# Gated windowed cross-attention and a capacity-limited top-2 mixture-of-experts layer

A Trainium2 kernel in raw Bass, and a series of changes to it. Each change is traced through the code, then its result is given.

The kernel runs three blocks in turn: `attention_block` works through pairs of sequences and writes `x1_d` and `xn2_d` to DRAM, `routing_block` turns router logits into slots and weights, and `expert_block` dispatches tokens, runs the experts and collects their rows. In `expert_block` every engine walks the same steps; at step u a stage with lag L handles unit u - L, and units share buffers of two to four slots. The tensor engine fills the PSUM banks `DS`, `GU` and `EO`, the scalar engine applies Silu and makes the rounded halves such as `h_hi`, and the vector engine makes the remainders such as `h_lo`, so that products are sums of split matmuls. Nothing but counted semaphores, such as `gu_done`, `hid_done` and `h_lo_done`, orders the engines: a stage waits for its producer's count, mostly n + 1, and a slot is rewritten behind a count that shows, directly or through an earlier wait, the previous user's readers done.

## The inputs

The reference program's inputs, by name, type and shape:

~~~text
x: float32 [128, 128, 256]
ctx_1024: float32 [128, 128, 256]
g_xattn: float32 [1]
g_ffn: float32 [1]
L0_xattn_wq: float32 [256, 256]
L0_xattn_wk: float32 [256, 256]
L0_xattn_wv: float32 [256, 256]
L0_xattn_wo_w: float32 [256, 256]
L0_xattn_wo_b: float32 [256]
L0_ffn_w_router: float32 [256, 16]
L0_ffn_w_fc: float32 [16, 256, 128]
L0_ffn_w_gate: float32 [16, 256, 128]
L0_ffn_w_proj: float32 [16, 128, 256]
~~~

## The kernel

This version passes the check below. Parts that the changes do not touch are left out, as marked.

~~~python
from contextlib import ExitStack
import numpy as np
import concourse.bass as bass
from concourse import mybir
F32 = mybir.dt.float32
F32R = mybir.dt.float32r
BF16 = mybir.dt.bfloat16
I32 = mybir.dt.int32
ALU = mybir.AluOpType
ACT = mybir.ActivationFunctionType
AX_X = mybir.AxisListType.X
P = 128
SEQS, SEQ, DIM = 128, 128, 256
HEADS = 16
DK = DIM // HEADS
WINDOW = 64
KC = DIM // P
PAIRS = SEQS // 2
UNITS = 8
EXPERTS, TOPK, HID = 16, 2, 128
CAP = TOPK * SEQ // EXPERTS
SLOTS = EXPERTS * CAP
GROUP = P // CAP
GROUPS = SEQS // GROUP
EPS = 1e-5
FAR = float(2.0 ** 100)
EARLY = SEQS - 4
QB = SEQ // 32
def wait_for(eng, sem, value):
    if isinstance(value, int) and value <= 0:
        return
    eng.wait_ge(sem, value)
class Pair:
    def __init__(self, i, c):
        self.i, self.c = i, c
    def __add__(self, d):
        return Pair(self.i, self.c + d)
    def __sub__(self, d):
        return Pair(self.i, self.c - d)
    @property
    def n(self):
        return self.i * 2 + self.c
    @property
    def par(self):
        return self.c % 2
    @property
    def half(self):
        return self.i + self.c // 2
    @property
    def beyond(self):
        return self.i * 2 + self.c - PAIRS if isinstance(self.i, int) else -1
    @property
    def real(self):
        return not isinstance(self.i, int) or 0 <= self.i * 2 + self.c < PAIRS
    def landed(self):
        return (self.half + 1) * 16
def attention_block(nc, ctx, T, D):
    def sb(name, shape, dt=F32):
        return ctx.enter_context(nc.sbuf_tensor(name, shape, dt))
    def pb(name):
        return ctx.enter_context(nc.psum_tensor(name, [P, 512], F32))
    def sem(name):
        return ctx.enter_context(nc.semaphore(name))
# ... lines 64 to 77 left out
    own = sb("own_sb", [P, 4 * QB])
    ident = sb("ident_sb", [P, P])
    ident_b = sb("ident_b", [P, P], BF16)
    ones = sb("ones_r", [P, P], F32R)
# ... lines 82 to 126 left out
    ST = [pb(f"ST{i}") for i in range(4)]
    PO = pb("PO")
    F0, F1, F2 = pb("F0"), pb("F1"), pb("F2")
    names = ("consts_in wproj_in w_split gate_tanh setup_dve setup_pool tb_done "
             "ln_stats ln_aggr rstd_done off_done ve_done xn_done xb_done "
# ... lines 132 to 136 left out
             "x2t_done x2t_copied rt_done lt_copied lg_done logits_done "
             "dve_passed pe_passed pool_passed soft_step soft_exp").split()
    M = {n: sem(n) for n in names}
    x_in = [sem("x_in0"), sem("x_in1")]
# ... lines 141 to 144 left out
    def seq(n, b):
        return n.n * 2 + b
# ... lines 147 to 156 left out
    def _(sp):
        for k, name in enumerate(("wq", "wk", "wv", "wo")):
            sp.dma_start(stage[:, k], D[name].rearrange("(k p) e -> p k e", p=P)).then_inc(M["wproj_in"], 16)
        for dst, name in ((cos, "cos"), (sin, "sin"), (band_f, "band"), (qmask, "qmask"), (ident, "ident"),
                          (own, "own")):
            sp.dma_start(dst[:], D[name]).then_inc(M["consts_in"], 16)
# ... lines 163 to 165 left out
        sp.dma_start(gates[:, 1:2], D["g_ffn"].partition_broadcast(P)).then_inc(M["consts_in"], 16)
        half = EXPERTS * 2 * HID
        flat = T["w_in"][:]
        expert_weights = [(flat[:, k * half:(k + 1) * half].rearrange("p (e f n) -> p e f n", e=EXPERTS, f=2)[:, :, f],
                           D[name][:, k * P:(k + 1) * P].rearrange("e c n -> c e n"))
                          for k in range(KC) for f, name in enumerate(("w_gate", "w_fc"))]
        expert_weights.append((flat[:, KC * half:].rearrange("p (e n) -> p e n", e=EXPERTS),
                               D["w_proj"].rearrange("e h c -> h e c")))
        def step(s):
            n = s + 4
            if n.real:
                wait_for(sp, M["xn_done"], (n - 1).n)
                sp.dma_start(x_in_sb[:, n.par], D["x"][bass.ds(n.n * 2, 2)].rearrange("b t c -> t b c")) \
                    .then_inc(x_in[n.par], 16)
            n = s + 3
            if n.real:
                wait_for(sp, M["ct_lo_done"], (n - 1).n)
                sp.dma_start(c_in_sb[:, n.par:n.par + 1].rearrange("p o k b t -> p o (k b t)"),
                             D["ctx_t"][bass.ds(n.n, 1)].rearrange("o p f -> p o f")).then_inc(c_in[n.par], 16)
            n = s
            if n.real:
                wait_for(sp, M["xb_done"], (n - 1).n)
                sp.dma_start(xr_sb[:, n.par], D["x"][bass.ds(n.n * 2, 2)].rearrange("b t c -> t b c")) \
                    .then_inc(xr_in[n.par], 16)
            if s.beyond == -4:
                sp.dma_start(T["rev"][:], D["rev"]).then_inc(T["tables_in"], 16)
                sp.dma_start(T["before_f"][:], D["before"]).then_inc(T["tables_in"], 16)
            if isinstance(s.i, int) and 0 <= s.c - (PAIRS - 4) < len(expert_weights):
                dst, src = expert_weights[s.c - (PAIRS - 4)]
                sp.wait_ge(M["w_split"], 2)
                sp.dma_start(dst, src).then_inc(T["w_landed"], 16)
            n = s - 2
            if n.real:
                sp.wait_ge(M["x1_done"], (n + 1).n)
                sp.dma_start(D["x1_d"][:, bass.ds(n.n * 2, 2)], x1[:, n.par]).then_inc(x1_out[n.par], 16)
                sp.wait_ge(M["xn2_done"], (n + 1).n)
                sp.dma_start(D["xn2_d"][:, bass.ds(n.n * 2, 2)], xn2[:, n.par]).then_inc(xn2_out[n.par], 16)
# ... lines 203 to 265 left out
        def step(s):
            if (s - 2).real:
                scale_of_norm2(s - 2)
            if (s + 2).real:
                scale_of_norm(s + 2)
            if (s - 1).real:
                residual(s - 1)
            if (s + 1).real:
                rotate(s + 1, "k")
                rotate(s + 1, "q")
                query_rest(s + 1)
                key_rest(s + 1)
            if (s + 2).real:
                context_rest(s + 2)
        run(pool, step)
    @block.scalar
    def _(act):
        act.wait_ge(M["consts_in"], 16 * 10)
        act.activation(gates[:, 2:4], gates[:, 0:2], ACT.Tanh).then_inc(M["gate_tanh"], 1)
        act.wait_ge(M["wproj_in"], 64)
        act.activation(w_hi[:].rearrange("p a k e -> p (a k e)"), stage.rearrange("p a k e -> p (a k e)"), ACT.Copy) \
            .then_inc(M["w_split"], 1)
        def exp_unit(n, b, i):
            act.wait_ge(M["shifted"], seq(n, b) * 4 + i + 1)
            wait_for(act, M["pv_done"], (seq(n, b) - 2) * 4 + i + 1)
            act.activation(probs_t[:, b, i].rearrange("p j q -> p (j q)"), ST[i][:], ACT.Exp) \
                .then_inc(M["probs_done"], 1)
        def copy_out_t(n, b):
            act.wait_ge(M["pv_done"], seq(n, b) * 4 + 4)
            wait_for(act, M["o2_done"], seq(n, b) - 1)
            act.activation(out_t[:, b].rearrange("p i q -> p (i q)"), PO[:], ACT.Copy).then_inc(M["ot_copied"], 1)
        def input_head(n):
            wait_for(act, M["qt_done"], n.n)
            act.wait_ge(M["tx_done"], (n + 1).n)
            act.activation(xt_hi[:].rearrange("p k b t -> p (k b t)"), F0[:], ACT.Copy).then_inc(M["xt_hi_done"], 1)
        def context_head(n):
            wait_for(act, M["v_done"], n.n)
            act.wait_ge(c_in[n.par], n.landed())
            act.activation(ct_hi[:].rearrange("p k b t -> p (k b t)"),
                           c_in_sb[:, n.par].rearrange("p k b t -> p (k b t)"), ACT.Copy).then_inc(M["ct_hi_done"], 1)
        def copy_normed2_t(n):
            act.wait_ge(M["x2t_done"], (n + 1).n)
            wait_for(act, M["rt_done"], n.n)
            act.activation(x2t[:].rearrange("p k b t -> p (k b t)"), F2[:], ACT.Copy).then_inc(M["x2t_copied"], 1)
        def copy_logits_t(n):
            act.wait_ge(M["rt_done"], (n + 1).n)
            wait_for(act, M["lg_done"], n.n)
            act.activation(lt_sb[:], F2[0:64, 0:SEQ], ACT.Copy).then_inc(M["lt_copied"], 1)
        def copy_values(n):
            act.wait_ge(M["v_done"], (n + 1).n)
            act.wait_ge(M["setup_pool"], 2)
            wait_for(act, M["pv_done"], (n - 1).n * 8)
            act.activation(v_aug[:, n.par, :, :, 0:DK].rearrange("p b h d -> p (b h) d"),
                           F0[:].rearrange("p (h d) -> p h d", d=DK), ACT.Copy).then_inc(M["v_ready"], 1)
        def attention_head(n):
            act.wait_ge(M["at_done"], (n + 1).n)
            wait_for(act, M["wo_done"], n.n)
            act.activation(at_hi[:].rearrange("p k b t -> p (k b t)"), F2[:], ACT.Copy).then_inc(M["at_hi_done"], 1)
        def key_head(n):
            wait_for(act, M["scores_done"], (n - 1).n * 8)
            act.wait_ge(M["k_rotated"], (n + 1).n)
            act.activation(k_hi[:, n.par].rearrange("p k b t -> p (k b t)"),
                           k_rot[:].rearrange("p k t -> p (k t)"), ACT.Copy).then_inc(M["k_hi_done"], 1)
        def query_head(n):
            act.wait_ge(M["q_rotated"], (n + 1).n)
            wait_for(act, M["q_rest_done"], n.n)
            act.activation(q_head[:].rearrange("p k t -> p (k t)"), q_rot[:].rearrange("p k t -> p (k t)"), ACT.Copy) \
                .then_inc(M["q_head_done"], 1)
        def masked_heads(n):
            wait_for(act, M["scores_done"], (n - 1).n * 8)
            act.wait_ge(M["q_head_done"], (n + 1).n)
            for e in range(2):
                last = act.activation(q_hi[:, n.par, :, :, e].rearrange("p k b t -> p (k b) t"),
                                      q_head[:].rearrange("p k (b t) -> p (k b) t", b=2).bitcast(F32),
                                      ACT.Copy, scale=qmask[:, e:e + 1])
            last.then_inc(M["q_hi_done"], 1)
        def masked_rests(n):
            act.wait_ge(M["q_rest_done"], (n + 1).n)
            for e in range(2):
                last = act.activation(q_lo[:, n.par, :, :, e].rearrange("p k b t -> p (k b) t"),
                                      q_rest[:].rearrange("p k (b t) -> p (k b) t", b=2),
                                      ACT.Copy, scale=qmask[:, e:e + 1])
            last.then_inc(M["q_lo_done"], 1)
        def normed(n):
# ... lines 350 to 362 left out
        def step(s):
            if (s - 1).real:
                copy_out_t(s - 1, 1)
            if (s + 2).real:
                normed(s + 2)
            if (s - 2).real:
                normed2(s - 2)
            if (s - 1).real:
                attention_head(s - 1)
            if s.real:
                for i in range(4):
                    exp_unit(s, 0, i)
                copy_out_t(s, 0)
            if (s - 2).real:
                copy_normed2_t(s - 2)
            if (s + 1).real:
                key_head(s + 1)
                query_head(s + 1)
                masked_heads(s + 1)
                copy_values(s + 1)
            if (s - 2).real:
                copy_logits_t(s - 2)
            if (s + 1).real:
                masked_rests(s + 1)
            if s.real:
                for i in range(4):
                    exp_unit(s, 1, i)
            if (s + 2).real:
                context_head(s + 2)
                input_head(s + 2)
            if s.beyond == 0:
                early = T["scaled"][:, 0:EARLY].rearrange("p b e -> p (b e)")
                act.wait_ge(M["soft_step"], 2)
                act.activation(early, early, ACT.Exp).then_inc(M["soft_exp"], 1)
        run(act, step)
    @block.vector
    def _(dve):
# ... lines 400 to 403 left out
        dve.tensor_scalar(tb[:], tb[:], gates[:, 2:3], None, ALU.mult).then_inc(M["tb_done"], 1)
        dve.tensor_copy(ident_b[:], ident[:]).then_inc(M["setup_dve"], 1)
        for j in range(4):
            dve.tensor_copy(band[:, j], band_f[:]).then_inc(M["setup_dve"], 1)
# ... lines 408 to 435 left out
        def input_rest(n):
            dve.wait_ge(M["xt_hi_done"], (n + 1).n)
            dve.tensor_tensor(xt_lo[:].rearrange("p k b t -> p (k b t)"), F0[:],
                              xt_hi[:].rearrange("p k b t -> p (k b t)").bitcast(F32), ALU.subtract) \
                .then_inc(M["xt_lo_done"], 1)
# ... lines 441 to 462 left out
        def attention_rest(n):
            dve.wait_ge(M["at_hi_done"], (n + 1).n)
            dve.tensor_tensor(at_lo[:].rearrange("p k b t -> p (k b t)"), F2[:],
                              at_hi[:].rearrange("p k b t -> p (k b t)").bitcast(F32), ALU.subtract) \
                .then_inc(M["at_lo_done"], 1)
# ... lines 468 to 485 left out
        def keep_logits(n):
            dve.wait_ge(M["lg_done"], (n + 1).n)
            dve.tensor_copy(logits[:, bass.ds(n.n * 2, 2), :],
                            F2[:, 256:320].rearrange("p (b e) -> p b e", e=32)[:, :, 0:EXPERTS]) \
                .then_inc(M["logits_done"], 1)
        def early_softmax(part):
            row, early, early_logits = T["row"][:, :, 0:EARLY], T["scaled"][:, 0:EARLY], logits[:, 0:EARLY]
            def per_seq(a):
                return a.rearrange("p (b o) -> p b o", o=1).broadcast_to([P, EARLY, EXPERTS])
            if part == 0:
                dve.wait_ge(M["logits_done"], EARLY // 2)
                dve.tensor_reduce(row[:, 0], early_logits, AX_X, ALU.max).then_inc(M["soft_step"], 1)
            if part == 1:
                dve.wait_ge(M["soft_step"], 1)
                dve.tensor_tensor(early, early_logits, per_seq(row[:, 0]), ALU.subtract).then_inc(M["soft_step"], 1)
            if part == 2:
                dve.wait_ge(M["soft_exp"], 1)
                dve.tensor_reduce(row[:, 1], early, AX_X, ALU.add).then_inc(M["soft_step"], 1)
                dve.wait_ge(M["soft_step"], 3)
                dve.reciprocal(row[:, 2], row[:, 1]).then_inc(M["soft_step"], 1)
            if part == 3:
                dve.wait_ge(M["soft_step"], 4)
                dve.tensor_tensor(early, early, per_seq(row[:, 2]), ALU.mult).then_inc(M["soft_step"], 1)
        def step(s):
            if s.real:
                partial_max(s, 0)
            if (s - 1).real:
                normalise(s - 1, 1)
            if s.real:
                shift_of(s, 0)
            if s.beyond == 0:
                early_softmax(0)
                early_softmax(1)
            if (s + 1).real:
                scale(s + 1, "k")
            if (s - 1).real:
                attention_rest(s - 1)
            if (s + 1).real:
                scale(s + 1, "q")
            if s.real:
                partial_max(s, 1)
            if (s + 3).real:
                norm_stats(s + 3)
            if s.real:
                shift_of(s, 1)
            if (s - 2).real:
                keep_logits(s - 2)
            if (s - 1).real:
                residual(s - 1)
            if s.real:
                normalise(s, 0)
            if (s - 1).real:
                residual_stats(s - 1)
            if (s + 2).real:
                input_rest(s + 2)
            if s.beyond == 0:
                early_softmax(2)
            if s.beyond == 1:
                early_softmax(3)
        run(dve, step)
    @block.tensor
    def _(pe):
        pe.wait_ge(M["consts_in"], 16 * 10)
        pe.wait_ge(M["w_split"], 2)
        pe.wait_ge(M["setup_dve"], 8)
        def split_matmul(out, lhs, rhs, first=True, last=True):
            (lh, ll), (rh, rl) = lhs, rhs
            pe.matmul(out, lh, rh, start=first, stop=False)
            pe.matmul(out, ll, rh, start=False, stop=False)
            return pe.matmul(out, lh, rl, start=False, stop=last)
# ... lines 556 to 572 left out
        def turn_max(n, b):
            pe.wait_ge(M["part_done"], seq(n, b) * 4 + 4)
            wait_for(pe, M["ot_copied"], seq(n, b))
            pe.transpose(PO[:, 0:P], part_max[:].rearrange("p i d c -> p (i d c)"), ident[:]) \
                .then_inc(M["turned_done"], 1)
        def subtract_max(n, b):
# ... lines 579 to 594 left out
        def untranspose(n, b):
# ... lines 596 to 601 left out
            for i in range(4):
                last = pe.transpose(F2[:, i * SEQ:(i + 1) * SEQ], out_t[:, b, i], ident[:])
            last.then_inc(M["o2_done"], 1)
        def transposes(F, src):
            for k in range(KC):
                for b in range(2):
                    last = pe.transpose(F[:, (2 * k + b) * SEQ:(2 * k + b + 1) * SEQ], src[:, b, k * P:(k + 1) * P],
                                        ident[:])
            return last
        def project(F, w, hi, lo, m):
            for k in range(KC):
                last = split_matmul(F[:, m * 2 * SEQ:(m + 1) * 2 * SEQ],
                                    [t[:, w, k, m * P:(m + 1) * P] for t in (w_hi, w_lo)],
                                    [t[:, k].rearrange("p b t -> p (b t)") for t in (hi, lo)],
                                    k == 0, k == KC - 1)
            return last
        def apply(F, w, hi, lo, b):
            for k in range(KC):
                last = split_matmul(F[:, b * DIM:(b + 1) * DIM], [t[:, k, b] for t in (hi, lo)],
                                    [t[:, w, k] for t in (w_hi, w_lo)], k == 0, k == KC - 1)
            return last
        def inputs_t(n):
            pe.wait_ge(M["xn_done"], (n + 1).n)
            wait_for(pe, M["v_ready"], n.n)
            transposes(F0, xn).then_inc(M["tx_done"], 1)
        def normed2_t(n):
            pe.wait_ge(M["xn2_done"], (n + 1).n)
            pe.wait_ge(M["at_lo_done"], (n + 2).n if (n + 1).real else PAIRS)
            transposes(F2, xn2[:, n.par]).then_inc(M["x2t_done"], 1)
# ... lines 631 to 637 left out
        def logits_t(n):
            pe.wait_ge(M["lt_copied"], (n + 1).n)
            pe.sem_inc(M["pe_passed"], 1)
            pe.transpose(F2[:, 256:320], lt_sb[:], ident[0:64, 0:64]).then_inc(M["lg_done"], 1)
        def query_projection(n, m):
            if m == 0:
# ... lines 644 to 660 left out
        def attention_t(n):
            pe.wait_ge(M["att_done"], n.n * 2 + 2)
            transposes(F2, att).then_inc(M["at_done"], 1)
# ... lines 664 to 673 left out
        def step(s):
            if s.real:
                scores(s, 0)
            if (s - 1).real:
                untranspose(s - 1, 1)
            if (s + 1).real:
                key_projection(s + 1)
                query_projection(s + 1, 0)
            if s.real:
                turn_max(s, 0)
            if (s + 1).real:
                query_projection(s + 1, 1)
            if (s - 1).real:
                attention_t(s - 1)
            if s.real:
                subtract_max(s, 0)
                values_unit(s, 0, 0)
                values_unit(s, 0, 1)
            if (s - 2).real:
                normed2_t(s - 2)
            if s.real:
                values_unit(s, 0, 2)
                values_unit(s, 0, 3)
                scores(s, 1)
            if (s + 1).real:
                value_projection(s + 1)
            if (s - 2).real:
                router(s - 2)
            if (s - 1).real:
                output_projection(s - 1, 0)
            if s.real:
                turn_max(s, 1)
            if (s - 1).real:
                output_projection(s - 1, 1)
            if (s - 2).real:
                logits_t(s - 2)
            if s.real:
                subtract_max(s, 1)
                untranspose(s, 0)
                values_unit(s, 1, 0)
                values_unit(s, 1, 1)
            if (s + 2).real:
                inputs_t(s + 2)
            if s.real:
                values_unit(s, 1, 2)
                values_unit(s, 1, 3)
        run(pe, step)
def routing_block(nc, ctx, T, D):
    def sb(name, shape, dt=F32):
        return ctx.enter_context(nc.sbuf_tensor(name, shape, dt))
    def sem(name):
        return ctx.enter_context(nc.semaphore(name))
    NB = 32
    BANKS = SEQS // NB
# ... lines 728 to 735 left out
    kept = sb("kept", [P, TOPK, SEQS])
    slot = sb("slot", [P, TOPK, SEQS])
    seq_row = sb("seq_row_sb", [P, SEQS])
    rev, before_f = T["rev"], T["before_f"]
    before = sb("before_b", [P, P], BF16)
    ones = sb("ones_b", [P, P], BF16)
    ranks = [ctx.enter_context(nc.psum_tensor(f"ranks{i}", [P, 512], F32)) for i in range(TOPK * BANKS)]
    logits, gates = T["logits"], T["gates"]
    place, collect_row, weight = T["place"], T["collect_row"], T["weight"]
    CH = T["chunks"]
# ... lines 746 to 750 left out
    def per_seq(a):
        return a.rearrange("p (b o) -> p b o", o=1).broadcast_to([P, SEQS, EXPERTS])
    @block.sync
    def _(sp):
        sp.dma_start(T["iota"][:], D["iota_c"]).then_inc(consts2_in, 16)
        sp.dma_start(T["ident2"][:], D["ident"]).then_inc(consts2_in, 16)
        sp.dma_start(seq_row[:], D["seq_row"]).then_inc(consts2_in, 16)
    @block.scalar
    def _(act):
# ... lines 760 to 764 left out
        for c in range(CH):
            act.activation(w_hi[:, c], w_in[:, c], ACT.Copy).then_inc(heads_done, 1)
    @block.gpsimd
    def _(pool):
# ... lines 769 to 788 left out
    def _(dve):
        count = [0]
        def then(instruction):
            count[0] += 1
            instruction.then_inc(step_done, 1)
            dve.wait_ge(step_done, count[0])
# ... lines 795 to 800 left out
        def per_late(a):
            return a.rearrange("p (b o) -> p b o", o=1).broadcast_to([P, SEQS - EARLY, EXPERTS])
# ... lines 803 to 817 left out
                                              in0=chosen[:, 0].rearrange("p b e -> p (b e)"), scalar=-4.0,
                                              in1=scaled[:].rearrange("p b e -> p (b e)"),
                                              op0=ALU.mult, op1=ALU.add))
        then(dve.tensor_scalar(weight[:], prob[:], gates[:, 3:4], None, ALU.mult))
        for k in range(TOPK):
            dve.wait_ge(ranks_done, k + 1)
            for c in range(BANKS):
                last = dve.scalar_tensor_tensor(
                    out=equal[:, k, c * NB:(c + 1) * NB].rearrange("p b e -> p (b e)"),
                    in0=ranks[k * BANKS + c][:, 0:NB * EXPERTS], scalar=1.0,
                    in1=chosen[:, k, c * NB:(c + 1) * NB].rearrange("p b e -> p (b e)"),
                    op0=ALU.add, op1=ALU.mult)
            then(last)
            then(dve.tensor_reduce(rank[:, k], equal[:, k], AX_X, ALU.add))
        then(dve.tensor_tensor(place[:], equal[:, 0], equal[:, 1], ALU.add))
        then(dve.tensor_scalar(kept[:], rank[:], float(CAP), float(EXPERTS), ALU.min, ALU.mult))
        then(dve.tensor_tensor(slot[:], kept[:], rev_e[:], ALU.subtract))
        dve.wait_ge(consts2_in, 48)
        then(dve.tensor_tensor(collect_row[:], slot[:],
                               seq_row[:].rearrange("p (o b) -> p o b", o=1).broadcast_to([P, TOPK, SEQS]), ALU.add))
LOOP = 2 * GROUP
class Unit:
    def __init__(self, i, c):
        self.i, self.c = i + c // LOOP, c % LOOP
    def __sub__(self, d):
        return Unit(self.i, self.c - d)
    @property
    def n(self):
        return self.i * LOOP + self.c
    @property
    def group(self):
        return self.i * 2 + self.c // GROUP
    @property
    def side(self):
        return self.c // GROUP
    @property
    def j(self):
        return self.c % GROUP
    def slot(self, ring):
        return self.c % ring
    def turn(self, ring):
        return self.n % ring
    def landed(self, ring, each=16):
        return (self.n // ring + 1) * each
def expert_block(nc, ctx, T, D):
    LOAD, HEAD, PICK, DISPATCH, GATE, HIDDEN, OUTPUT, FETCH, COLLECT = -14, -11, -10, -9, 0, 1, 2, 12, 14
    FIRST, LAST = LOAD, SEQS + COLLECT
    def sb(name, shape, dt=F32):
        return ctx.enter_context(nc.sbuf_tensor(name, shape, dt))
    def sem(name):
        return ctx.enter_context(nc.semaphore(name))
    def pb(name):
        return ctx.enter_context(nc.psum_tensor(name, [P, 512], F32))
    tiles = T["scaled"][:].rearrange("p b e -> p (b e)").rearrange("p (n c) -> p n c", c=DIM)
    x_in_sb, xr = tiles[:, 0:4], tiles[:, 4:8]
    x_hi = sb("x_hi", [P, 4, DIM], F32R)
    x_lo = sb("x_lo", [P, 2, DIM], F32R)
    pick = sb("pick", [P, 2, SLOTS], F32R)
    s_hi = sb("s_hi", [P, 2, KC, EXPERTS, GROUP, CAP], F32R)
    s_lo = sb("s_lo", [P, 2, KC, EXPERTS, GROUP, CAP], F32R)
    gate = sb("gate", [P, 2, 2, HID])
    h_hi = sb("h_hi", [P, 2, 2, P], F32R)
    h_lo = sb("h_lo", [P, 2, 2, P], F32R)
    eo = sb("eo", [P, 3, 2, DIM])
    first = sb("first", [P, 3, DIM])
    second = sb("second", [P, 3, DIM])
    ident, iota = T["ident2"], T["iota"]
    place, collect_row, weight = T["place"], T["collect_row"], T["weight"]
    half = EXPERTS * 2 * HID
    w_gu = [T[w][:, 0:KC * half].rearrange("p (k n) -> p k n", k=KC) for w in ("we_hi", "we_lo")]
    w_down = [T[w][:, KC * half:] for w in ("we_hi", "we_lo")]
    names = ("x_hi_done x_lo_done pick_done ds_done s_hi_done s_lo_done gu_done gate_done "
             "hid_done h_hi_done h_lo_done eo_done eo_copied y_part_done out_done").split()
    M = {n: sem(n) for n in names}
    x_in = [sem(f"xn2_in{r}") for r in range(4)]
    rows_in = [sem(f"rows_in{r}") for r in range(3)]
    x1_in = [sem(f"x1_in{r}") for r in range(4)]
    eo_out = [sem(f"eo_out{r}") for r in range(3)]
    y_out = [sem(f"y_out{r}") for r in range(4)]
    DS = [pb("DS0"), pb("DS1")]
    EO = [pb("EO0"), pb("EO1")]
    GU = [pb("GU0"), pb("GU1")]
    block = ctx.enter_context(nc.Block())
    def on_at(u):
        return lambda lag: 0 <= u - lag < SEQS
    def run(eng, step):
        head, tail = LOOP, SEQS - LOOP
        for u in range(FIRST, head):
            step(lambda lag: Unit(0, u - lag), on_at(u))
        with eng.Fori(head // LOOP, tail // LOOP) as i:
            for c in range(LOOP):
                step(lambda lag: Unit(i, c - lag), lambda lag: True)
        for u in range(tail, LAST):
            step(lambda lag: Unit(0, u - lag), on_at(u))
    def run_flat(eng, step):
        for u in range(FIRST, LAST):
            step(lambda lag: Unit(0, u - lag), on_at(u))
    def flat(a):
        return a.rearrange("p a b -> p (a b)")
    def tokens(buf, n):
        return buf[:, n.side, :, :, n.j].rearrange("p k e s -> p (k e) s")
    @block.sync
    def _(sp):
        def step(unit, on):
            n = unit(LOAD)
            if on(LOAD):
                wait_for(sp, M["x_hi_done"], n.n - 3)
                wait_for(sp, M["x_lo_done"], n.n - 3)
                sp.dma_start(x_in_sb[:, n.turn(4):n.turn(4) + 1], D["xn2_d"][:, bass.ds(n.n, 1)]) \
                    .then_inc(x_in[n.turn(4)], 16)
            n = unit(FETCH)
            if on(FETCH):
                wait_for(sp, y_out[n.turn(4)], (n - 4).landed(4))
                sp.dma_start(xr[:, n.turn(4):n.turn(4) + 1], D["x1_d"][:, bass.ds(n.n, 1)]) \
                    .then_inc(x1_in[n.turn(4)], 16)
            n = unit(COLLECT)
            if on(COLLECT):
                sp.wait_ge(M["out_done"], n.n + 1)
                sp.dma_start(D["out"][bass.ds(n.n, 1)].rearrange("b t c -> t b c"),
                             xr[:, n.turn(4):n.turn(4) + 1]).then_inc(y_out[n.turn(4)], 16)
        run_flat(sp, step)
        for r, q in enumerate(y_out):
            sp.wait_ge(q, 16 * len(range(r, SEQS, 4)))
    @block.gpsimd
    def _(pool):
        def step(unit, on):
            n = unit(FETCH)
            if on(FETCH):
                for r, q in enumerate(eo_out):
                    pool.wait_ge(q, len(range(r, (n.group + 1) * GROUP, 3)) * 16)
                wait_for(pool, M["out_done"], n.n - 2)
                for k, dst in ((0, first), (1, second)):
                    pool.indirect_dma_start(
                        out=dst[:, n.turn(3)], out_offset=None,
                        in_=D["eo_d"][n.group].rearrange("r e c -> (r e) c"),
                        in_offset=bass.IndirectOffsetOnAxis(ap=collect_row[:, k, n.n:n.n + 1], axis=0)) \
                        .then_inc(rows_in[n.turn(3)], 16)
        run_flat(pool, step)
    @block.scalar
    def _(act):
        def step(unit, on):
            n = unit(HIDDEN)
            if on(HIDDEN):
                act.wait_ge(M["hid_done"], n.n + 1)
                wait_for(act, M["eo_done"], n.n - 1)
                act.activation(flat(h_hi[:, n.slot(2)]), flat(gate[:, n.slot(2)]), ACT.Copy) \
                    .then_inc(M["h_hi_done"], 1)
            n = unit(OUTPUT)
            if on(OUTPUT):
                act.wait_ge(M["eo_done"], n.n + 1)
                wait_for(act, eo_out[n.turn(3)], (n - 3).landed(3))
                act.activation(flat(eo[:, n.turn(3)]), EO[n.slot(2)][:], ACT.Copy).then_inc(M["eo_copied"], 1)
            n = unit(OUTPUT)
            if on(OUTPUT):
                act.wait_ge(M["eo_copied"], n.n + 1)
                act.dma_start(D["eo_d"][n.group][:, n.j * 2:n.j * 2 + 2], eo[:, n.turn(3)]) \
                    .then_inc(eo_out[n.turn(3)], 16)
            n = unit(HEAD)
            if on(HEAD):
                act.wait_ge(x_in[n.turn(4)], n.landed(4))
                wait_for(act, M["ds_done"], n.n - 3)
                act.activation(x_hi[:, n.turn(4)], x_in_sb[:, n.turn(4)], ACT.Copy).then_inc(M["x_hi_done"], 1)
            n = unit(GATE)
            if on(GATE):
                act.wait_ge(M["gu_done"], n.n + 1)
                wait_for(act, M["h_lo_done"], n.n - 1)
                act.activation(gate[:, n.slot(2)], GU[n.slot(2)][:].rearrange("p (e f n) -> p e f n", e=2, f=2)[:, :, 0],
                               ACT.Silu).then_inc(M["gate_done"], 1)
            n = unit(DISPATCH)
            if on(DISPATCH):
                act.wait_ge(M["ds_done"], n.n + 1)
                wait_for(act, M["gu_done"], (n.group - 1) * GROUP)
                act.activation(tokens(s_hi, n), DS[n.slot(2)][:].rearrange("p (k e s) -> p (k e) s", k=KC, s=CAP),
                               ACT.Copy).then_inc(M["s_hi_done"], 1)
        run_flat(act, step)
    @block.vector
    def _(dve):
        def step(unit, on):
            n = unit(HIDDEN)
            if on(HIDDEN):
                dve.wait_ge(M["h_hi_done"], n.n + 1)
                wait_for(dve, M["eo_done"], n.n - 1)
                dve.tensor_tensor(flat(h_lo[:, n.slot(2)]), flat(gate[:, n.slot(2)]),
                                  flat(h_hi[:, n.slot(2)]).bitcast(F32), ALU.subtract).then_inc(M["h_lo_done"], 1)
            n = unit(PICK)
            if on(PICK):
                dve.wait_ge(M["x_hi_done"], n.n + 1)
                wait_for(dve, M["ds_done"], n.n - 1)
                dve.tensor_tensor(x_lo[:, n.slot(2)], x_in_sb[:, n.turn(4)], x_hi[:, n.turn(4)].bitcast(F32),
                                  ALU.subtract).then_inc(M["x_lo_done"], 1)
                dve.tensor_tensor(pick[:, n.slot(2)].rearrange("p (e s) -> p e s", s=CAP),
                                  place[:, bass.ds(n.n, 1)].rearrange("p o (e s) -> p (o e) s", s=1)
                                  .broadcast_to([P, EXPERTS, CAP]),
                                  iota[:].rearrange("p (e s) -> p e s", s=CAP), ALU.is_equal) \
                    .then_inc(M["pick_done"], 1)
            n = unit(GATE)
            if on(GATE):
                gu = GU[n.slot(2)][:].rearrange("p (e f n) -> p e f n", e=2, f=2)
                dve.wait_ge(M["gate_done"], n.n + 1)
                dve.tensor_tensor(gate[:, n.slot(2)], gate[:, n.slot(2)], gu[:, :, 1], ALU.mult).then_inc(M["hid_done"], 1)
            n = unit(COLLECT)
            if on(COLLECT):
                dve.wait_ge(rows_in[n.turn(3)], n.landed(3, 32))
                dve.wait_ge(x1_in[n.turn(4)], n.landed(4))
                dve.scalar_tensor_tensor(out=xr[:, n.turn(4)], in0=first[:, n.turn(3)],
                                         scalar=weight[:, 0, bass.ds(n.n, 1)], in1=xr[:, n.turn(4)],
                                         op0=ALU.mult, op1=ALU.add).then_inc(M["y_part_done"], 1)
            n = unit(DISPATCH)
            if on(DISPATCH):
                dve.wait_ge(M["s_hi_done"], n.n + 1)
                dve.tensor_tensor(tokens(s_lo, n), DS[n.slot(2)][:].rearrange("p (k e s) -> p (k e) s", k=KC, s=CAP),
                                  tokens(s_hi, n).bitcast(F32), ALU.subtract).then_inc(M["s_lo_done"], 1)
            n = unit(COLLECT)
            if on(COLLECT):
                dve.wait_ge(M["y_part_done"], n.n + 1)
                dve.scalar_tensor_tensor(out=xr[:, n.turn(4)], in0=second[:, n.turn(3)],
                                         scalar=weight[:, 1, bass.ds(n.n, 1)], in1=xr[:, n.turn(4)],
                                         op0=ALU.mult, op1=ALU.add).then_inc(M["out_done"], 1)
        run_flat(dve, step)
    @block.tensor
    def _(pe):
        def split_matmul(out, lhs, rhs, first=True, last=True):
            (lh, ll), (rh, rl) = lhs, rhs
            pe.matmul(out, lh, rh, start=first, stop=False)
            pe.matmul(out, ll, rh, start=False, stop=False)
            return pe.matmul(out, lh, rl, start=False, stop=last)
        def step(unit, on):
            n = unit(OUTPUT)
            if on(OUTPUT):
                for done in ("h_hi_done", "h_lo_done"):
                    pe.wait_ge(M[done], n.n + 1)
                wait_for(pe, M["eo_copied"], n.n - 1)
                for e in range(2):
                    at = n.j * (2 * DIM) + e * DIM
                    last = split_matmul(EO[n.slot(2)][:, e * DIM:(e + 1) * DIM],
                                        [h[:, n.slot(2), e] for h in (h_hi, h_lo)],
                                        [w[:, at:at + DIM] for w in w_down])
                last.then_inc(M["eo_done"], 1)
            n = unit(GATE)
            if on(GATE):
                for done in ("s_hi_done", "s_lo_done"):
                    pe.wait_ge(M[done], (n.group + 1) * GROUP)
                wait_for(pe, M["hid_done"], n.n - 1)
                for part in range(4):
                    at = n.j * (4 * HID) + part * HID
                    for k in range(KC):
                        last = split_matmul(GU[n.slot(2)][:, part * P:(part + 1) * P],
                                            [w[:, k, at:at + HID] for w in w_gu],
                                            [t[:, n.side, k, n.j * 2 + part // 2].rearrange("p b s -> p (b s)")
                                             for t in (s_hi, s_lo)], k == 0, k == KC - 1)
                last.then_inc(M["gu_done"], 1)
            n = unit(DISPATCH)
            if on(DISPATCH):
                pe.wait_ge(M["pick_done"], n.n + 1)
                pe.wait_ge(M["x_hi_done"], n.n + 1)
                pe.wait_ge(M["x_lo_done"], n.n + 1)
                wait_for(pe, M["s_lo_done"], n.n - 1)
                slot = n.slot(4)
                for k in range(KC):
                    out = DS[n.slot(2)][:, k * SLOTS:(k + 1) * SLOTS]
                    pe.matmul(out, x_hi[:, slot, k * P:(k + 1) * P], pick[:, n.slot(2)], start=True, stop=False)
                    last = pe.matmul(out, x_lo[:, n.slot(2), k * P:(k + 1) * P], pick[:, n.slot(2)],
                                     start=False, stop=True)
                last.then_inc(M["ds_done"], 1)
        run(pe, step)
def flamingo_kernel(nc, D):
    with ExitStack() as outer:
        def sb(name, shape, dt=F32):
            return outer.enter_context(nc.sbuf_tensor(name, shape, dt))
        D["x1_d"] = nc.dram_tensor("x1_d", [P, SEQS, DIM], F32).ap()
        D["xn2_d"] = nc.dram_tensor("xn2_d", [P, SEQS, DIM], F32).ap()
        D["eo_d"] = [nc.dram_tensor(f"eo_d{g}", [P, EXPERTS, DIM], F32).ap() for g in range(GROUPS)]
        T = {"gates": sb("gates", [P, 4]), "logits": sb("logits", [P, SEQS, EXPERTS])}
        size = KC * EXPERTS * 2 * HID + EXPERTS * DIM
        T["chunks"] = size // 1024
        T["scaled"] = sb("scaled", [P, SEQS, EXPERTS])
        T["row"] = sb("row", [P, 3, SEQS])
        T["rev"], T["before_f"] = sb("rev_sb", [P, EXPERTS]), sb("before_f", [P, P])
        T["tables_in"] = outer.enter_context(nc.semaphore("tables_in"))
        T["w_landed"] = outer.enter_context(nc.semaphore("w_landed"))
        T["iota"], T["ident2"] = sb("iota_sb", [P, SLOTS]), sb("ident2", [P, P])
        with ExitStack() as ctx:
            T["w_in"] = ctx.enter_context(nc.sbuf_tensor("w_in", [P, size], F32))
            attention_block(nc, ctx, T, D)
        T["we_lo"] = sb("we_lo", [P, size], F32R)
        T["we_hi"] = sb("we_hi", [P, size], F32R)
        T["place"] = T["logits"]
        T["collect_row"] = sb("collect_row", [P, TOPK, SEQS], I32)
        T["weight"] = sb("weight", [P, TOPK, SEQS])
        with ExitStack() as ctx:
            routing_block(nc, ctx, T, D)
        with ExitStack() as ctx:
            expert_block(nc, ctx, T, D)
def kernel(**inputs):
    import concourse.bacc as bacc
# ... lines 1113 to 1119 left out
    angle = inv_freq[:, None] * np.arange(SEQ, dtype=np.float32)[None, :]
    at = np.arange(P)
    arrays = {
        "x": a["x"], "ctx_t": ctx_t, "g_xattn": a["g_xattn"], "g_ffn": a["g_ffn"],
# ... lines 1124 to 1127 left out
        "cos": np.cos(angle).astype(np.float32), "sin": np.sin(angle).astype(np.float32),
        "band": np.where(np.abs(at[:, None] - at[None, :]) <= WINDOW, 0.0, -FAR).astype(np.float32),
        "qmask": np.stack([np.where(at // DK % 2 == e, float(DK) ** 0.5, 0.0) for e in range(2)], 1).astype(np.float32),
        "own": (at[:, None] % 32 == np.arange(4 * QB)[None, :]).astype(np.float32),
        "ident": np.eye(P, dtype=np.float32),
        "rev": np.broadcast_to(EXPERTS - np.arange(EXPERTS, dtype=np.float32), (P, EXPERTS)).copy(),
        "before": (at[:, None] < at[None, :]).astype(np.float32),
        "iota_c": np.broadcast_to(np.arange(SLOTS, dtype=np.float32) % CAP + 1.0, (P, SLOTS)).copy(),
        "seq_row": np.broadcast_to(np.arange(SEQS) % GROUP * float(SLOTS), (P, SEQS)).astype(np.float32),
    }
    nc = bacc.Bacc("TRN2", target_bir_lowering=False, num_devices=1)
    D = {n: nc.dram_tensor(n, v.shape, F32, kind="ExternalInput").ap() for n, v in arrays.items()}
    D["out"] = nc.dram_tensor("out", [SEQS, SEQ, DIM], F32, kind="ExternalOutput").ap()
# ... lines 1141 to 1144 left out
~~~

## The check

Each version is built for the chip and then run in the instruction-level simulator with its race detector on. The run must end, and the outputs must be finite and agree with the reference within bounds. A version can fail by a data race (a PSUM bank conflict among them), a semaphore race, a deadlock, NaN or inf, wrong values, a read of memory that it has not written, or a refusal by the build. The simulator fills memory that was never written with NaN and refuses most reads of bytes that still belong to an earlier tile.

## Change 1, to the kernel above

~~~diff
--- before.py
+++ after.py
@@ -860,7 +860,7 @@
     def landed(self, ring, each=16):
         return (self.n // ring + 1) * each
 def expert_block(nc, ctx, T, D):
-    LOAD, HEAD, PICK, DISPATCH, GATE, HIDDEN, OUTPUT, FETCH, COLLECT = -14, -11, -10, -9, 0, 1, 2, 12, 14
+    LOAD, HEAD, PICK, DISPATCH, GATE, HIDDEN, OUTPUT, FETCH, COLLECT = -14, -11, -10, -9, 0, 2, 3, 13, 15
     FIRST, LAST = LOAD, SEQS + COLLECT
     def sb(name, shape, dt=F32):
         return ctx.enter_context(nc.sbuf_tensor(name, shape, dt))
@@ -887,7 +887,7 @@
     w_gu = [T[w][:, 0:KC * half].rearrange("p (k n) -> p k n", k=KC) for w in ("we_hi", "we_lo")]
     w_down = [T[w][:, KC * half:] for w in ("we_hi", "we_lo")]
     names = ("x_hi_done x_lo_done pick_done ds_done s_hi_done s_lo_done gu_done gate_done "
-             "hid_done h_hi_done h_lo_done eo_done eo_copied y_part_done out_done").split()
+             "hid_done ht_done h_hi_done h_lo_done eo_done eo_copied y_part_done out_done").split()
     M = {n: sem(n) for n in names}
     x_in = [sem(f"xn2_in{r}") for r in range(4)]
     rows_in = [sem(f"rows_in{r}") for r in range(3)]
@@ -895,6 +895,7 @@
     eo_out = [sem(f"eo_out{r}") for r in range(3)]
     y_out = [sem(f"y_out{r}") for r in range(4)]
     DS = [pb("DS0"), pb("DS1")]
+    HT = [pb("HT0"), pb("HT1")]
     EO = [pb("EO0"), pb("EO1")]
     GU = [pb("GU0"), pb("GU1")]
     block = ctx.enter_context(nc.Block())
@@ -958,9 +959,9 @@
         def step(unit, on):
             n = unit(HIDDEN)
             if on(HIDDEN):
-                act.wait_ge(M["hid_done"], n.n + 1)
+                act.wait_ge(M["ht_done"], n.n + 1)
                 wait_for(act, M["eo_done"], n.n - 1)
-                act.activation(flat(h_hi[:, n.slot(2)]), flat(gate[:, n.slot(2)]), ACT.Copy) \
+                act.activation(flat(h_hi[:, n.slot(2)]), HT[n.slot(2)][:, 0:2 * P], ACT.Copy) \
                     .then_inc(M["h_hi_done"], 1)
             n = unit(OUTPUT)
             if on(OUTPUT):
@@ -997,7 +998,7 @@
             if on(HIDDEN):
                 dve.wait_ge(M["h_hi_done"], n.n + 1)
                 wait_for(dve, M["eo_done"], n.n - 1)
-                dve.tensor_tensor(flat(h_lo[:, n.slot(2)]), flat(gate[:, n.slot(2)]),
+                dve.tensor_tensor(flat(h_lo[:, n.slot(2)]), HT[n.slot(2)][:, 0:2 * P],
                                   flat(h_hi[:, n.slot(2)]).bitcast(F32), ALU.subtract).then_inc(M["h_lo_done"], 1)
             n = unit(PICK)
             if on(PICK):
@@ -1053,18 +1054,25 @@
                                         [h[:, n.slot(2), e] for h in (h_hi, h_lo)],
                                         [w[:, at:at + DIM] for w in w_down])
                 last.then_inc(M["eo_done"], 1)
+            n = unit(HIDDEN)
+            if on(HIDDEN):
+                pe.wait_ge(M["hid_done"], n.n + 1)
+                wait_for(pe, M["h_lo_done"], n.n - 1)
+                for e in range(2):
+                    last = pe.transpose(HT[n.slot(2)][:, e * P:(e + 1) * P], gate[:, n.slot(2), e], ident[:])
+                last.then_inc(M["ht_done"], 1)
             n = unit(GATE)
             if on(GATE):
                 for done in ("s_hi_done", "s_lo_done"):
                     pe.wait_ge(M[done], (n.group + 1) * GROUP)
                 wait_for(pe, M["hid_done"], n.n - 1)
-                for part in range(4):
-                    at = n.j * (4 * HID) + part * HID
+                for e in range(2):
+                    at = n.j * (4 * HID) + e * 2 * HID
                     for k in range(KC):
-                        last = split_matmul(GU[n.slot(2)][:, part * P:(part + 1) * P],
-                                            [w[:, k, at:at + HID] for w in w_gu],
-                                            [t[:, n.side, k, n.j * 2 + part // 2].rearrange("p b s -> p (b s)")
-                                             for t in (s_hi, s_lo)], k == 0, k == KC - 1)
+                        last = split_matmul(GU[n.slot(2)][:, e * 2 * HID:(e + 1) * 2 * HID],
+                                            [t[:, n.side, k, n.j * 2 + e].rearrange("p b s -> p (b s)")
+                                             for t in (s_hi, s_lo)],
+                                            [w[:, k, at:at + 2 * HID] for w in w_gu], k == 0, k == KC - 1)
                 last.then_inc(M["gu_done"], 1)
             n = unit(DISPATCH)
             if on(DISPATCH):
~~~

The change makes the token slots the stationary operand of the matmuls into `GU`, adds PE transposes of `gate` into new `HT` buffers counted by `ht_done`, and moves HIDDEN and later stages one step later. Two things are to be checked: whether the `gate` and `HT` slots stay unwritten until their last readers finish, and whether `GU`, `gate` and `HT` carry the layouts their readers index.

The Silu of unit n rewrites the `gate` slot of n - 2 behind `wait_for(act, M["h_lo_done"], n.n - 1)`. That count includes the subtraction of n - 2, which waits on `h_hi_done`; the copy behind that waits on `ht_done`, so both transposes of n - 2 have read `gate`. The transposes of n carry the same `h_lo_done` count, and that copy and subtraction are the only readers of `HT`. Both pairs of slots hold.

Each `GU` matmul has 128 token slots as stationary columns and `2 * HID` = 256 moving weight columns, so tokens lie on partitions and each expert's columns run gate, then fc, as `"p (e f n) -> p e f n"` reads them. The second expert's start clears the bank's bits and not its data, as the Trainium skill states in "PSUM — Partial Sum Buffer". The transposes put hidden units on the partitions of `HT`, the layout that `h_hi` and `h_lo` need against `w_down`. `DS`, `HT`, `EO` and `GU` take eight banks, exactly what PSUM has.

Verdict: it passes the check.

Result: the version passed the check.

## Change 2, on top of change 1

~~~diff
--- before.py
+++ after.py
@@ -860,7 +860,7 @@
     def landed(self, ring, each=16):
         return (self.n // ring + 1) * each
 def expert_block(nc, ctx, T, D):
-    LOAD, HEAD, PICK, DISPATCH, GATE, HIDDEN, OUTPUT, FETCH, COLLECT = -14, -11, -10, -9, 0, 2, 3, 13, 15
+    LOAD, HEAD, PICK, DISPATCH, GATE, HIDDEN, OUTPUT, FETCH, COLLECT = -14, -11, -10, -9, 0, 1, 2, 12, 14
     FIRST, LAST = LOAD, SEQS + COLLECT
     def sb(name, shape, dt=F32):
         return ctx.enter_context(nc.sbuf_tensor(name, shape, dt))
@@ -981,7 +981,7 @@
             n = unit(GATE)
             if on(GATE):
                 act.wait_ge(M["gu_done"], n.n + 1)
-                wait_for(act, M["h_lo_done"], n.n - 1)
+                wait_for(act, M["ht_done"], n.n - 1)
                 act.activation(gate[:, n.slot(2)], GU[n.slot(2)][:].rearrange("p (e f n) -> p e f n", e=2, f=2)[:, :, 0],
                                ACT.Silu).then_inc(M["gate_done"], 1)
             n = unit(DISPATCH)
~~~

The change moves HIDDEN, OUTPUT, FETCH and COLLECT one step earlier and makes the Silu into `gate` wait on `ht_done` instead of `h_lo_done`. Two things are to be checked: whether the waits of the tensor, scalar and vector queues can all be met at the shorter lags, and whether every read of a `gate` slot has finished once `ht_done` reaches the awaited count.

At step u the tensor queue holds OUTPUT of u - 2, HIDDEN of u - 1, then GATE of u. OUTPUT needs `h_hi_done` and `h_lo_done` at u - 1, and the transposes need `hid_done` at u; step u - 1 supplies all three. The scalar queue needs `ht_done` at u, `eo_done` at u - 1 and `gu_done` at u + 1 from tensor work of step u, and the Silu's `ht_done` count of u - 1 comes from step u - 1. The vector queue needs `h_hi_done` and `gate_done` from scalar work of step u. Within a step these waits run only from tensor to scalar to vector, so no circle forms.

The slot of n - 2 is read by the multiply, which the transposes follow through `hid_done`, and by the two transposes; the `h_hi` copy and the subtraction read `HT`. The second transpose raises `ht_done`, and matmuls complete in program order, as the Trainium skill states in "TensorE: Matmul & The Clock Gate". A count of n - 1 therefore covers every read.

Verdict: it passes the check.

Result: the version passed the check.

## Change 3, on top of change 1

~~~diff
--- before.py
+++ after.py
@@ -981,7 +981,7 @@
             n = unit(GATE)
             if on(GATE):
                 act.wait_ge(M["gu_done"], n.n + 1)
-                wait_for(act, M["h_lo_done"], n.n - 1)
+                wait_for(act, M["ht_done"], n.n - 1)
                 act.activation(gate[:, n.slot(2)], GU[n.slot(2)][:].rearrange("p (e f n) -> p e f n", e=2, f=2)[:, :, 0],
                                ACT.Silu).then_inc(M["gate_done"], 1)
             n = unit(DISPATCH)
~~~

The change makes the scalar engine's Silu into `gate` wait on `ht_done` instead of `h_lo_done`, with the same count. Two things are to be checked: whether the transposes counted by `ht_done` are the last accesses to the `gate` slot being rewritten, and whether each `HT` slot is still held until the subtraction into `h_lo` has read it.

The `gate` slot of unit n - 2 is written by its Silu and by the multiply that raises `hid_done`. Two transposes then read it behind `hid_done` at n - 1, while the copy into `h_hi` and the subtraction into `h_lo` read `HT`. Only the second transpose carries `.then_inc(M["ht_done"], 1)`, but a transpose is a matmul and this engine completes matmuls in program order. So `ht_done` at n - 1, which is 1 for unit 2, shows both transposes of n - 2 finished, and no access to the slot remains.

`HT` is held by a separate line, `wait_for(pe, M["h_lo_done"], n.n - 1)`, ahead of the transposes of n. It covers the subtraction of n - 2, which itself follows the copy of n - 2 through `h_hi_done`, so both readers are done. The Silu's wait is also met: at step u the transposes of u - 2 stand before the GATE matmuls of u and need `hid_done` at u - 1 and `h_lo_done` at u - 3, both from step u - 2.

Verdict: it passes the check.

Result: the version passed the check.

## Change 4, on top of change 3

~~~diff
--- before.py
+++ after.py
@@ -959,9 +959,9 @@
         def step(unit, on):
             n = unit(HIDDEN)
             if on(HIDDEN):
-                act.wait_ge(M["ht_done"], n.n + 1)
+                act.wait_ge(M["hid_done"], n.n + 1)
                 wait_for(act, M["eo_done"], n.n - 1)
-                act.activation(flat(h_hi[:, n.slot(2)]), HT[n.slot(2)][:, 0:2 * P], ACT.Copy) \
+                act.activation(flat(h_hi[:, n.slot(2)]), flat(gate[:, n.slot(2)]), ACT.Copy) \
                     .then_inc(M["h_hi_done"], 1)
             n = unit(OUTPUT)
             if on(OUTPUT):
~~~

The change makes the scalar engine's copy into `h_hi` wait on `hid_done` and read `gate`, instead of waiting on `ht_done` and reading `HT`. Two things are to be checked: whether the vector engine's read of `HT`, behind `h_hi_done`, is ordered after the transposes that write it, and whether `h_hi` holds the layout that the subtraction into `h_lo` and the matmuls into `EO` need.

The copy into `h_hi` of unit n now waits on `hid_done` at n + 1, and the transposes that write `HT[n.slot(2)]` wait on the same count. The subtraction reads `HT` behind `h_hi_done`, which only that copy raises. For unit 0, `hid_done` at 1 thus releases copy and transposes side by side. The remaining `ht_done` wait, the Silu's, stands after the copy in step 2, while the subtraction leads the vector queue there. The vector engine is ordered behind tensor work only as far as the DISPATCH matmuls of step 1; the transposes come next. The write and the read of `HT[0]` share one PSUM bank with no order between them. The Trainium skill, in "PSUM — Partial Sum Buffer", states that the hardware does not arbitrate such a pair and raises an error.

On layout, `h_hi` now has tokens on partitions and `HT` has hidden units, so `h_lo` is no small remainder, although `split_matmul` omits `ll` times `rl`. That first matters in `EO`, formed for unit 0 in step 3, after the collision.

Verdict: it fails with a data race.

Result: the version failed with a data race.

~~~text
PsumBankConflict: PSUM bank conflict (core 0): DVE READ(HT0) and the earlier PE WRITE(HT0) both use PSUM bank 2, partitions 0-31, and nothing orders them: the earlier instruction is PE instruction #11538 and engine DVE is only synchronized with PE instructions through #11536. Two engines may not access one 2048-byte PSUM bank within the same 32-partition quadrant at the same time, reads included and whether or not their bytes overlap (here partitions 0-127 on PE and 0-127 on DVE): the bank is one single-ported RAM per partition and the hardware does not arbitrate. On trn2 the NEFF runs to completion and NRT reports TRAINIUM_NC_ERROR_TYPE_PSUM_COLLISION (NRT_EXEC_COMPLETED_WITH_ERR, code 1004), a colliding read can return corrupted data and a colliding Activation or DVE write is mostly dropped; measured for every pairing of a PE write, an Activation read or write and a DVE read or write in one block, clean across quadrants and across banks. Order the two with a semaphore wait, or put them on different banks. (neuron-cc's scheduler fences such pairs, in a pass concourse does not run; Tile serializes the accesses to each PSUM bank.)
[cut]
~~~
